# A change to a kernel

A Trainium2 kernel in raw Bass. Each change is traced through the code before it is run; then its result is given, and at the end why.

## The inputs

The reference program's inputs, by name, type and shape:

~~~text
dense_ctx: float32 [512, 16]
ids: int32 [512, 39]
tbl_0: float32 [12500, 16]
tbl_1: float32 [1000, 16]
tbl_2: float32 [1000, 16]
tbl_3: float32 [125000, 16]
tbl_4: float32 [125000, 16]
tbl_5: float32 [12500, 16]
tbl_6: float32 [12500, 16]
tbl_7: float32 [1250, 16]
tbl_8: float32 [125000, 16]
tbl_9: float32 [12500, 16]
tbl_10: float32 [12500, 16]
tbl_11: float32 [12500, 16]
tbl_12: float32 [1250, 16]
tbl_13: float32 [125000, 16]
tbl_14: float32 [1250, 16]
tbl_15: float32 [1000, 16]
tbl_16: float32 [1000, 16]
tbl_17: float32 [125000, 16]
tbl_18: float32 [1000, 16]
tbl_19: float32 [12500, 16]
tbl_20: float32 [1000, 16]
tbl_21: float32 [1250, 16]
tbl_22: float32 [1250, 16]
tbl_23: float32 [1000, 16]
tbl_24: float32 [12500, 16]
tbl_25: float32 [125000, 16]
tbl_26: float32 [125000, 16]
tbl_27: float32 [125000, 16]
tbl_28: float32 [1250, 16]
tbl_29: float32 [1000, 16]
tbl_30: float32 [12500, 16]
tbl_31: float32 [12500, 16]
tbl_32: float32 [1000, 16]
tbl_33: float32 [1000, 16]
tbl_34: float32 [1250, 16]
tbl_35: float32 [1250, 16]
tbl_36: float32 [12500, 16]
tbl_37: float32 [1000, 16]
tbl_38: float32 [12500, 16]
W_top1: float32 [272, 512]
b_top1: float32 [512]
W_top2: float32 [512, 256]
b_top2: float32 [256]
W_top3: float32 [256, 1]
L0_rec_W0: float32 [1521, 128]
L0_rec_W1: float32 [4992, 128]
~~~

## The kernel

This version passes the check below.

~~~python
import numpy as np
import concourse.bass as bass
from concourse import mybir
from contextlib import ExitStack
FIELDS, DIM, BATCH, CIN = 39, 16, 512, 128
TILE = 128
TILES = BATCH // TILE
CHUNKS = 4
CB = TILE // CHUNKS
COLS = CB * DIM
SHIFTS = 3
KT = 7
SPLIT = [3, 4, 5]
EARLY = 2
PE_ORDER = [k for k in range(KT) if k not in SPLIT] + SPLIT
ROWS = SHIFTS * FIELDS
LAST_ROWS = 2 * FIELDS
PERIODIC = ROWS + KT - 1
GB = 128 // DIM
GROUPS = CB // GB
QUARTERS = 4
CTX, H1, H2 = 16, 512, 256
VOCAB = [12500, 1000, 1000, 125000, 125000, 12500, 12500, 1250, 125000, 12500, 12500, 12500, 1250, 125000, 1250, 1000,
         1000, 125000, 1000, 12500, 1000, 1250, 1250, 1000, 12500, 125000, 125000, 125000, 1250, 1000, 12500, 12500,
         1000, 1000, 1250, 1250, 12500, 1000, 12500]
SMALL_ROWS = 125
SMALL_VOCABS = (1000, 1250)
ORDER = sorted(range(FIELDS), key=lambda f: VOCAB[f])
OF_VOCAB = [VOCAB.count(v) for v in SMALL_VOCABS]
SMALL = sum(OF_VOCAB)
ROWS_EACH = [v // SMALL_ROWS for v in SMALL_VOCABS]
TABLE_ROWS = sum(n * r for n, r in zip(OF_VOCAB, ROWS_EACH))
VOCAB_ROWS = [slice(0, OF_VOCAB[0] * ROWS_EACH[0]), slice(OF_VOCAB[0] * ROWS_EACH[0], TABLE_ROWS)]
PARTS = 3
NEXT = 10
SMALL_BANKS = [(0, 10), (10, SMALL)]
W1_FIRST = KT * COLS // CIN
H1T, H2T = H1 // 128, H2 // 128
def dlrm_tower(nc, tables, ids, small_ids, small_tables, row_ids, ctx_t, w0_pq, w0_qp, w1, wt1, bt1, wt2, bt2, wt3, ident_c, diag_c, out):
    fp32, i32, bf16, fp16 = mybir.dt.float32, mybir.dt.int32, mybir.dt.bfloat16, mybir.dt.float16
    fp32r = mybir.dt.float32r
    ALU, ACT, AX = mybir.AluOpType, mybir.ActivationFunctionType, mybir.AxisListType
    ctx = ExitStack()
    with ctx:
        def sb(name, shape, dt=fp32):
            return ctx.enter_context(nc.sbuf_tensor(name, shape, dt))
        def sb_over(name, tensor_at, shape, dt):
            return nc.alloc_sbuf_tensor_at(name, shape, dt, offset=tensor_at)
        def sem(name):
            return ctx.enter_context(nc.semaphore(name))
        def sems(name, n):
            return [sem(f"{name}{i}") for i in range(n)]
        ids_sb = sb("ids_sb", [TILE, TILES, FIELDS], i32)
        emb = sb("emb", [TILE, TILES, FIELDS, DIM])
        emb_wrap = sb("emb_wrap", [TILE, PERIODIC, DIM])
        periodic = sb("periodic", [PERIODIC, CHUNKS, CB, DIM])
        left = sb("left", [ROWS, CHUNKS, CB, DIM])
        pairs_at = nc.sbuf_base
        pairs = sb("pairs", [128, CHUNKS, KT, COLS])
        w0_at = nc.sbuf_base
        w0_sb = sb("w0_sb", [ROWS, KT, CIN])
        z_high = sb("z_high", [ROWS, len(SPLIT), COLS], fp32r)
        z_low = sb_over("z_low", pairs_at, [128, CHUNKS, KT, COLS], fp32r)
        w0_high = sb("w0_high", [ROWS, len(SPLIT), CIN], fp32r)
        w0_low = sb_over("w0_low", w0_at, [ROWS, KT, CIN], fp32r)
        x1 = sb("x1", [CIN, 2, CB, DIM])
        x1_t = sb("x1_t", [128, 2, GROUPS, CIN])
        x0_diag = sb("x0_diag", [128, 2, GROUPS, FIELDS + 1, GB])
        g_sb = sb("g_sb", [CIN, FIELDS + 1, BATCH])
        wt3_sb = sb("wt3_sb", [128, H2T])
        bt1_sb = sb("bt1_sb", [128, H1T])
        bt2_sb = sb("bt2_sb", [128, H2T])
        ctx_part = sb("ctx_part", [128, H1T, BATCH])
        sum1 = g_sb[:, FIELDS, :]
        sum2 = x1[:, 0, :, :].rearrange("p b d -> p (b d)")
        y_sb = x1[0:1, 1, :, :].rearrange("p b d -> p (b d)")
        ident = sb("ident", [128, 128])
        diag = sb("diag", [128, GB])
        spare = pairs[:, :, :, :].rearrange("p c k n -> p (c k n)")
        w1_sb = spare[:, 0:FIELDS * CIN].rearrange("p (m o) -> p m o", m=FIELDS)
        wt1_at = FIELDS * CIN
        wt1_sb = spare[:, wt1_at:wt1_at + 2 * H1].rearrange("p (k j) -> p k j", k=2)
        wt2_at = wt1_at + 2 * H1
        wt2_sb = spare[:, wt2_at:wt2_at + H1T * H2].rearrange("p (k j) -> p k j", k=H1T)
        h1, h2 = g_sb[:, 0:H1T, :], g_sb[:, H1T:H1T + H2T, :]
        stage = g_sb[:, :, :].rearrange("p m b -> p (m b)")
        w0_stage = stage[0:ROWS, 0:2 * KT * CIN]
        at = 2 * KT * CIN
        table = stage[:, at:at + TABLE_ROWS * DIM].rearrange("p (r d) -> p r d", d=DIM)
        at += TABLE_ROWS * DIM
        parts = stage[:, at:at + TABLE_ROWS * DIM * PARTS // 2].bitcast(bf16).rearrange("p (r n d) -> p r n d", n=PARTS, d=DIM)
        at += TABLE_ROWS * DIM * PARTS // 2
        ids_all = stage[:, at:at + (SMALL + NEXT) * TILE].bitcast(i32)
        at += (SMALL + NEXT) * TILE
        ids_16 = stage[:, at:at + (SMALL + NEXT) * TILE // 2].bitcast(fp16)
        at += (SMALL + NEXT) * TILE // 2
        rest = stage[:, at:at + TABLE_ROWS * DIM].rearrange("p (r d) -> p r d", d=DIM)
        one_hot_next = stage[:, at:at + NEXT * ROWS_EACH[0] * TILE // 2].bitcast(bf16).rearrange("p (r b) -> p r b", b=TILE)
        one_hot = spare[:, 0:TABLE_ROWS * TILE // 2].bitcast(bf16).rearrange("p (r b) -> p r b", b=TILE)
        at += NEXT * ROWS_EACH[0] * TILE // 2
        wt1_ctx = stage[0:CTX, at:at + H1]
        ctx_sb = x1[0:CTX, 0, :, :].rearrange("p b d -> p (b d)")
        row_of = sb("row_of", [128, len(SMALL_VOCABS), max(ROWS_EACH)])
        bank = [ctx.enter_context(nc.psum_tensor(f"bank{i}", [128, 512], fp32)) for i in range(8)]
        ps_in, ps_x1, ps_x1t, ps_x0t = bank[0:4], bank[4:6], bank[6], bank[7]
        ps_g = ps_in
        ps_picked = [ps_in[0], ps_in[1], ps_x1[0]]
        ps_ctx = [ps_in[2], ps_x1[1], ps_x1t, ps_x0t]
        ps_l2, ps_h1, ps_h2, ps_y = ps_x1t, [ps_x1[0], ps_x1[1], ps_x0t, ps_in[0]], ps_in[1:3], ps_in[3]
        s_ids = sem("s_ids")
        s_small_ids = sem("s_small_ids")
        s_tables = sems("s_tables", len(SMALL_VOCABS))
        s_next_ids = sem("s_next_ids")
        s_ids_16 = sem("s_ids_16")
        s_parts = sems("s_parts", len(SMALL_VOCABS))
        s_one_hot = sems("s_one_hot", len(SMALL_VOCABS))
        s_one_hot_next = sem("s_one_hot_next")
        s_picked = sems("s_picked", 3)
        s_small = sem("s_small")
        s_ones = sem("s_ones")
        s_rows = sems("s_rows", TILES)
        s_gathered = sem("s_gathered")
        s_consts = sem("s_consts")
        s_w0 = sem("s_w0")
        s_w1, s_mlp = sem("s_w1"), sem("s_mlp")
        s_ctx = sem("s_ctx")
        s_ctx_mm, s_ctx_part = sem("s_ctx_mm"), sem("s_ctx_part")
        s_w0_sum = sem("s_w0_sum")
        s_wrap = sem("s_wrap")
        s_in_t = sems("s_in_t", QUARTERS)
        s_periodic = sems("s_periodic", QUARTERS)
        s_left = sems("s_left", CHUNKS)
        s_shift = [sems(f"s_shift{c}_", KT) for c in range(CHUNKS)]
        s_z = sems("s_z", CHUNKS)
        s_z_high = sem("s_z_high")
        s_z_low = sems("s_z_low", CHUNKS)
        s_w0_high = sem("s_w0_high")
        s_l1 = sems("s_l1", CHUNKS)
        s_x1 = sems("s_x1", 2)
        s_xt = sem("s_xt")
        s_x1_t = sem("s_x1_t")
        s_diag = sem("s_diag")
        s_g = sems("s_g", GROUPS)
        s_g_sb = sems("s_g_sb", GROUPS)
        s_l2, s_sum2 = sem("s_l2"), sem("s_sum2")
        s_h1, s_h1_sum, s_h1_sb = sem("s_h1"), sem("s_h1_sum"), sem("s_h1_sb")
        s_h2, s_h2_sb = sem("s_h2"), sem("s_h2_sb")
        s_y, s_y_sb, s_out = sem("s_y"), sem("s_y_sb"), sem("s_out")
        block = ctx.enter_context(nc.Block())
        def before(t, c):
            return 2 * t + c // 2
        def gathered_from(t):
            return (SMALL, NEXT)[t] if t < 2 else 0
        @block.sync
        def _(sp):
            sp.dma_start(ids_sb[:, :, :], ids.rearrange("(t p) f -> p t f", p=TILE)).then_inc(s_ids, 16)
            sp.dma_start(row_of[:, :, :], row_ids).then_inc(s_small_ids, 16)
            mine = SMALL * TILE
            sp.dma_start(ids_all[:, 0:mine], small_ids[:, 0:mine].broadcast_to([128, mine])).then_inc(s_small_ids, 16)
            for v, rows in enumerate(VOCAB_ROWS):
                sp.dma_start(table[:, rows, :], small_tables.rearrange("p (r d) -> p r d", d=DIM)[:, rows, :]).then_inc(s_tables[v], 16)
            sp.dma_start(ids_all[:, mine:], small_ids[:, mine:].broadcast_to([128, NEXT * TILE])).then_inc(s_next_ids, 16)
            sp.dma_start(ctx_sb, ctx_t).then_inc(s_ctx, 16)
            sp.dma_start(wt1_ctx, wt1[2 * CIN:, :]).then_inc(s_ctx, 16)
            sp.dma_start(ident[:, :], ident_c).then_inc(s_consts, 16)
            sp.dma_start(diag[:, :], diag_c).then_inc(s_consts, 16)
            half = KT * CIN
            sp.dma_start(w0_stage[:, 0:half], w0_pq).then_inc(s_w0, 16)
            sp.dma_start(w0_stage[:, half:2 * half], w0_qp).then_inc(s_w0, 16)
            def replicas(t, first):
                transposed = 1 if first else sp.to_reg(t + 1)
                used = None if first else sp.to_reg(t)
                read = [None if first else sp.to_reg(CHUNKS * (t - 1) + c + 1) for c in range(CHUNKS)]
                for c in range(CHUNKS):
                    if c == 0:
                        for q in range(QUARTERS):
                            sp.wait_ge(s_periodic[q], transposed)
                    if not first:
                        sp.wait_ge(s_xt, read[c])
                    for j in range(SHIFTS):
                        start = (FIELDS - KT * j) % FIELDS
                        sp.dma_start(left[j * FIELDS:(j + 1) * FIELDS, c, :, :],
                                     periodic[start:start + FIELDS, c, :, :]).then_inc(s_left[c], 16)
                    if not first:
                        sp.wait_ge(s_l1[c], used)
                    for k in range(1, KT):
                        sp.dma_start(pairs[0:ROWS, c, k, :],
                                     periodic[k:k + ROWS, c, :, :].rearrange("p b d -> p (b d)")).then_inc(s_shift[c][k], 16)
            replicas(0, True)
            with sp.Fori(1, TILES) as t:
                replicas(t, False)
            w1_src = w1.rearrange("(m n) o -> n m o", n=CIN)
            sp.wait_ge(s_l1[0], TILES)
            sp.dma_start(w1_sb[:, 0:W1_FIRST, :], w1_src[:, 0:W1_FIRST, :]).then_inc(s_w1, 16)
            sp.wait_ge(s_l1[1], TILES)
            sp.dma_start(w1_sb[:, W1_FIRST:, :], w1_src[:, W1_FIRST:, :]).then_inc(s_w1, 16)
            sp.dma_start(wt1_sb, wt1[0:2 * CIN, :].rearrange("(k p) j -> p k j", p=CIN)).then_inc(s_mlp, 16)
            sp.dma_start(wt2_sb, wt2.rearrange("(k p) j -> p k j", p=128)).then_inc(s_mlp, 16)
            sp.dma_start(wt3_sb[:, :], wt3).then_inc(s_mlp, 16)
            sp.dma_start(bt1_sb[:, :], bt1).then_inc(s_mlp, 16)
            sp.dma_start(bt2_sb[:, :], bt2).then_inc(s_mlp, 16)
            sp.wait_ge(s_y_sb, 1)
            sp.dma_start(out.rearrange("b o -> o b"), y_sb).then_inc(s_out, 16)
            sp.wait_ge(s_out, 16)
        @block.gpsimd
        def _(pool):
            pool.wait_ge(s_ids, 16)
            for t in range(TILES):
                for f in range(gathered_from(t), FIELDS):
                    pool.indirect_dma_start(
                        out=emb[:, t, f, :], out_offset=None, in_=tables[f],
                        in_offset=bass.IndirectOffsetOnAxis(ap=ids_sb[:, t, f:f + 1], axis=0),
                    ).then_inc(s_rows[t], 16)
                    if t >= 2 and f == 3:
                        pool.wait_ge(s_rows[t - 1], 16 * (FIELDS - gathered_from(t - 1)))
                        pool.sem_inc(s_gathered, 1)
            pool.wait_ge(s_rows[TILES - 1], 16 * FIELDS)
            pool.sem_inc(s_gathered, 1)
        @block.vector
        def _(dve):
            def wrap(t, first):
                src = emb[:, bass.ds(t, 1), :, :].rearrange("p a f d -> p (a f) d")
                dve.wait_ge(s_small, 2 if first else 3)
                if not first:
                    dve.wait_ge(s_gathered, t)
                    for q in range(QUARTERS):
                        dve.wait_ge(s_in_t[q], t)
                ready = SMALL if first else FIELDS
                for r in range(0, PERIODIC, FIELDS):
                    n = min(ready, PERIODIC - r)
                    nc.vector.tensor_copy(emb_wrap[:, r:r + n, :], src[:, 0:n, :]).then_inc(s_wrap, 1)
                if first:
                    dve.wait_ge(s_rows[0], 16 * (FIELDS - SMALL))
                    for r in range(0, ROWS, FIELDS):
                        nc.vector.tensor_copy(emb_wrap[:, r + SMALL:r + FIELDS, :], src[:, SMALL:, :]).then_inc(s_wrap, 1)
            def products(t, c, first, tiles=range(KT)):
                a = left[:, c, :, :].rearrange("p b d -> p (b d)")
                for k in tiles:
                    z = b = pairs[0:ROWS, c, k, :]
                    if k == 0:
                        dve.wait_ge(s_left[c], 16 * SHIFTS * (t + 1))
                        if not first:
                            dve.wait_ge(s_l1[c], t)
                        b = periodic[0:ROWS, c, :, :].rearrange("p b d -> p (b d)")
                    else:
                        dve.wait_ge(s_shift[c][k], 16 * (t + 1))
                    nc.vector.tensor_tensor(z, b, a, ALU.mult).then_inc(s_z[c], 1)
            def low_parts(t, c):
                for i, k in enumerate(SPLIT):
                    dve.wait_ge(s_z_high, len(SPLIT) * (CHUNKS * t + c) + i + 1)
                    nc.vector.tensor_tensor(z_low[0:ROWS, c, k, :], pairs[0:ROWS, c, k, :], z_high[:, i, :].bitcast(fp32),
                                            ALU.subtract).then_inc(s_z_low[c], 1)
            def diagonal(t, c, first):
                n = CHUNKS * t + c
                dve.wait_ge(s_xt, n + 1)
                if not first or c >= 2:
                    for g in range(GROUPS):
                        dve.wait_ge(s_g[g], n - 1)
                src = ps_x0t[:, 0:GROUPS * FIELDS].rearrange("p (g m) -> p g m", g=GROUPS)
                nc.vector.tensor_tensor(
                    x0_diag[:, c % 2, :, 0:FIELDS, :],
                    src[:, :, :, None].broadcast_to([128, GROUPS, FIELDS, GB]),
                    diag[:, None, None, :].broadcast_to([128, GROUPS, FIELDS, GB]), ALU.mult).then_inc(s_diag, 1)
            dve.wait_ge(s_small_ids, 32)
            mine = SMALL * TILE
            nc.vector.tensor_copy(ids_16[:, 0:mine], ids_all[:, 0:mine]).then_inc(s_ids_16, 1)
            dve.wait_ge(s_ids_16, 1)
            def compares(v):
                f0, rows = sum(OF_VOCAB[:v]), VOCAB_ROWS[v].start
                for r in range(ROWS_EACH[v]):
                    n = OF_VOCAB[v]
                    nc.vector.tensor_scalar(
                        one_hot[:, rows + r * n:rows + (r + 1) * n, :].rearrange("p f b -> p (f b)"),
                        ids_16[:, f0 * TILE:(f0 + n) * TILE], row_of[:, v, r:r + 1], None,
                        ALU.is_equal).then_inc(s_one_hot[v], 1)
            def subtract_part(v, n):
                rows = VOCAB_ROWS[v]
                src, dst = (table[:, rows, :], rest[:, rows, :]) if n == 0 else (rest[:, rows, :], parts[:, rows, 2, :])
                dve.wait_ge(s_parts[v], 2 * n + 1)
                nc.vector.tensor_tensor(dst, src, parts[:, rows, n, :], ALU.subtract).then_inc(s_parts[v], 1)
            def sum_parts(q):
                dve.wait_ge(s_picked[q], 1)
                t, (f0, f1) = (0, SMALL_BANKS[q]) if q < 2 else (1, (0, NEXT))
                nc.vector.tensor_reduce(
                    emb[:, t, f0:f1, :],
                    ps_picked[q][:, 0:(f1 - f0) * PARTS * DIM].rearrange("p (f n d) -> p f d n", n=PARTS, d=DIM),
                    axis=AX.X, op=ALU.add).then_inc(s_small, 1)
            compares(0)
            subtract_part(0, 0)
            subtract_part(1, 0)
            subtract_part(0, 1)
            compares(1)
            subtract_part(1, 1)
            sum_parts(0)
            dve.wait_ge(s_w0, 32)
            half = KT * CIN
            nc.vector.tensor_tensor(w0_sb[:, :, :].rearrange("p k o -> p (k o)"), w0_stage[:, 0:half],
                                    w0_stage[:, half:2 * half], ALU.add).then_inc(s_w0_sum, 1)
            dve.wait_ge(s_consts, 32)
            for s in range(2):
                nc.vector.tensor_copy(x0_diag[:, s, :, FIELDS, :],
                                      diag[:, None, :].broadcast_to([128, GROUPS, GB])).then_inc(s_ones, 1)
            dve.wait_ge(s_next_ids, 16)
            nc.vector.tensor_copy(ids_16[:, mine:], ids_all[:, mine:]).then_inc(s_ids_16, 1)
            sum_parts(1)
            wrap(0, True)
            dve.wait_ge(s_ids_16, 2)
            for v in range(2):
                dve.wait_ge(s_parts[v], 4)
            for r in range(ROWS_EACH[0]):
                nc.vector.tensor_scalar(
                    one_hot_next[:, r * NEXT:(r + 1) * NEXT, :].rearrange("p f b -> p (f b)"),
                    ids_16[:, mine:], row_of[:, 0, r:r + 1], None, ALU.is_equal).then_inc(s_one_hot_next, 1)
            sum_parts(2)
            dve.wait_ge(s_w0_high, 1)
            nc.vector.tensor_tensor(w0_low[:, SPLIT[0]:SPLIT[-1] + 1, :], w0_sb[:, SPLIT[0]:SPLIT[-1] + 1, :],
                                    w0_high[:, :, :].bitcast(fp32), ALU.subtract).then_inc(s_w0_sum, 1)
            def tile(t, first=False, last=False):
                if first:
                    low_parts(t, 1)
                    products(t, 2, first)
                    low_parts(t, 2)
                    diagonal(t, 0, first)
                    products(t, 3, first)
                else:
                    low_parts(t, 0)
                    products(t, 2, first)
                    low_parts(t, 1)
                    products(t, 3, first)
                    low_parts(t, 2)
                    diagonal(t, 0, first)
                if not last:
                    wrap(t + 1, False)
                diagonal(t, 1, first)
                low_parts(t, 3)
                if not last:
                    products(t + 1, 0, False, range(EARLY))
                diagonal(t, 2, first)
                if not last:
                    products(t + 1, 0, False, range(EARLY, KT))
                diagonal(t, 3, first)
                if not last:
                    products(t + 1, 1, False)
            products(0, 0, True)
            low_parts(0, 0)
            products(0, 1, True)
            tile(0, first=True)
            with dve.Fori(1, TILES - 1) as t:
                tile(t)
            tile(TILES - 1, last=True)
            for j in range(H1T):
                dve.wait_ge(s_h1, j + 1)
                nc.vector.tensor_tensor(ctx_part[:, j, :], ps_h1[j][:, :], ctx_part[:, j, :], ALU.add).then_inc(s_h1_sum, 1)
        @block.scalar
        def _(act):
            def periodic_copy(t, q, first):
                act.wait_ge(s_in_t[q], t + 1)
                if q == 0 and not first:
                    for c in range(CHUNKS):
                        act.wait_ge(s_z[c], KT * t)
                dst = periodic[:, :, :, 4 * q:4 * q + 4].rearrange("p c b d -> p d (c b)")
                src = ps_in[q][0:PERIODIC, :].rearrange("p (d b) -> p d b", d=4)
                nc.scalar.copy(dst, src).then_inc(s_periodic[q], 1)
            def high_parts(t, c, first):
                for i, k in enumerate(SPLIT):
                    act.wait_ge(s_z[c], KT * t + k + 1)
                    if i == 0 and c > 0:
                        act.wait_ge(s_l1[c - 1], t + 1)
                    elif i == 0 and not first:
                        act.wait_ge(s_l1[CHUNKS - 1], t)
                    nc.scalar.copy(z_high[:, i, :], pairs[0:ROWS, c, k, :]).then_inc(s_z_high, 1)
            def x1_copy(t, c, first):
                s, n = c % 2, CHUNKS * t + c
                act.wait_ge(s_l1[c], t + 1)
                if not first or c >= 2:
                    act.wait_ge(s_xt, n - 1)
                nc.scalar.copy(x1[:, s, :, :].rearrange("p b d -> p (b d)"), ps_x1[s][:, :]).then_inc(s_x1[s], 1)
            def x1_t_copy(t, c, first):
                n = CHUNKS * t + c
                act.wait_ge(s_xt, n + 1)
                if not first or c >= 2:
                    for g in range(GROUPS):
                        act.wait_ge(s_g[g], n - 1)
                nc.scalar.copy(x1_t[:, c % 2, :, :].rearrange("p g n -> p (g n)"), ps_x1t[:, :]).then_inc(s_x1_t, 1)
            def g_copy(t, c):
                for g in range(GROUPS):
                    act.wait_ge(s_g[g], CHUNKS * t + c + 1)
                    col = t * TILE + c * CB + g * GB
                    nc.scalar.copy(g_sb[:, :, bass.ds(col, GB)],
                                   ps_g[g][:, 0:(FIELDS + 1) * GB].rearrange("p (m b) -> p m b", b=GB)
                                   ).then_inc(s_g_sb[g], 1)
            for n, src in enumerate((table, rest)):
                for v, rows in enumerate(VOCAB_ROWS):
                    if n == 0:
                        act.wait_ge(s_tables[v], 16)
                    else:
                        act.wait_ge(s_parts[v], 2)
                    nc.scalar.copy(parts[:, rows, n, :], src[:, rows, :]).then_inc(s_parts[v], 1)
            for j in range(H1T):
                if j == 2:
                    act.wait_ge(s_w0_sum, 1)
                    nc.scalar.copy(w0_high[:, :, :], w0_sb[:, SPLIT[0]:SPLIT[-1] + 1, :]).then_inc(s_w0_high, 1)
                act.wait_ge(s_ctx_mm, j + 1)
                nc.scalar.copy(ctx_part[:, j, :], ps_ctx[j][:, :]).then_inc(s_ctx_part, 1)
            for q in range(QUARTERS):
                periodic_copy(0, q, True)
            act.wait_ge(s_w0_sum, 1)
            def tile(t, first=False, last=False):
                high_parts(t, 0, first)
                high_parts(t, 1, first)
                x1_copy(t, 0, first)
                high_parts(t, 2, first)
                x1_copy(t, 1, first)
                x1_t_copy(t, 0, first)
                x1_copy(t, 2, first)
                x1_t_copy(t, 1, first)
                g_copy(t, 0)
                if not last:
                    for q in range(QUARTERS):
                        periodic_copy(t + 1, q, False)
                high_parts(t, 3, first)
                x1_copy(t, 3, first)
                x1_t_copy(t, 2, first)
                g_copy(t, 1)
                x1_t_copy(t, 3, first)
                g_copy(t, 2)
                g_copy(t, 3)
            tile(0, first=True)
            with act.Fori(1, TILES - 1) as t:
                tile(t)
            tile(TILES - 1, last=True)
            act.wait_ge(s_l2, 1)
            nc.scalar.copy(sum2, ps_l2[:, :]).then_inc(s_sum2, 1)
            for j in range(H1T):
                act.wait_ge(s_h1_sum, j + 1)
                nc.scalar.activation(h1[:, j, :], ctx_part[:, j, :], ACT.Relu,
                                     bias=bt1_sb[:, j:j + 1]).then_inc(s_h1_sb, 1)
            for j in range(H2T):
                act.wait_ge(s_h2, j + 1)
                nc.scalar.activation(h2[:, j, :], ps_h2[j][:, :], ACT.Relu,
                                     bias=bt2_sb[:, j:j + 1]).then_inc(s_h2_sb, 1)
            act.wait_ge(s_y, 1)
            nc.scalar.copy(y_sb, ps_y[0:1, :]).then_inc(s_y_sb, 1)
        @block.tensor
        def _(pe):
            def inputs_t(t, first):
                pe.wait_ge(s_wrap, 4 * t + 7)
                for q in range(QUARTERS):
                    if not first:
                        pe.wait_ge(s_g_sb[q], CHUNKS * (t - 1) + 1)
                    for i in range(4):
                        last = nc.tensor.transpose(ps_in[q][0:PERIODIC, i * TILE:(i + 1) * TILE],
                                                   emb_wrap[:, :, 4 * q + i], ident[:, :])
                    last.then_inc(s_in_t[q], 1)
            def layer1(t, c, first):
                s = c % 2
                if not first or c >= 2:
                    pe.wait_ge(s_x1[s], before(t, c))
                for k in PE_ORDER:
                    rows = ROWS if k < KT - 1 else LAST_ROWS
                    w, z = w0_sb[0:rows, k, :], pairs[0:rows, c, k, :]
                    if k not in SPLIT:
                        pe.wait_ge(s_z[c], KT * t + k + 1)
                        last = nc.tensor.matmul(ps_x1[s][:, :], w, z, start=k == 0, stop=k == PE_ORDER[-1])
                        continue
                    i = SPLIT.index(k)
                    pe.wait_ge(s_z_low[c], len(SPLIT) * t + i + 1)
                    w_high, w_low = w0_high[:, i, :], w0_low[:, k, :]
                    high, low = z_high[:, i, :], z_low[0:ROWS, c, k, :]
                    nc.tensor.matmul(ps_x1[s][:, :], w_low, high, start=False, stop=False)
                    nc.tensor.matmul(ps_x1[s][:, :], w_high, low, start=False, stop=False)
                    last = nc.tensor.matmul(ps_x1[s][:, :], w_high, high, start=False, stop=k == PE_ORDER[-1])
                last.then_inc(s_l1[c], 1)
            def chunk_t(t, c, first):
                n = CHUNKS * t + c
                pe.wait_ge(s_x1[c % 2], before(t, c) + 1)
                if not first or c >= 1:
                    pe.wait_ge(s_x1_t, n)
                    pe.wait_ge(s_diag, n)
                for g in range(GROUPS):
                    rows = slice(g * GB, (g + 1) * GB)
                    nc.tensor.transpose(ps_x1t[:, g * CIN:(g + 1) * CIN],
                                        x1[:, c % 2, rows, :].rearrange("p b d -> p (b d)"), ident[:, :])
                for g in range(GROUPS):
                    rows = slice(g * GB, (g + 1) * GB)
                    last = nc.tensor.transpose(ps_x0t[:, g * FIELDS:(g + 1) * FIELDS],
                                               left[0:FIELDS, c, rows, :].rearrange("p b d -> p (b d)"),
                                               ident[0:FIELDS, 0:FIELDS])
                last.then_inc(s_xt, 1)
            def g_products(t, c, first, last=False):
                n = CHUNKS * t + c
                pe.wait_ge(s_x1_t, n + 1)
                pe.wait_ge(s_diag, n + 1)
                for g in range(GROUPS):
                    if not first or c >= 1:
                        pe.wait_ge(s_g_sb[g], n)
                    pe.wait_ge(s_periodic[g], t + 1 if c == 0 or last else t + 2)
                    nc.tensor.matmul(ps_g[g][:, 0:(FIELDS + 1) * GB], x1_t[:, c % 2, g, :],
                                     x0_diag[:, c % 2, g, :, :].rearrange("p m b -> p (m b)"),
                                     start=True, stop=True).then_inc(s_g[g], 1)
            f = 0
            for v, (fields, rows) in enumerate(zip(OF_VOCAB, ROWS_EACH)):
                pe.wait_ge(s_one_hot[v], rows)
                pe.wait_ge(s_parts[v], 4)
                for i in range(fields):
                    q = int(f >= SMALL_BANKS[1][0])
                    at = (f - SMALL_BANKS[q][0]) * PARTS * DIM
                    for r in range(rows):
                        last = nc.tensor.matmul(ps_picked[q][:, at:at + PARTS * DIM],
                                                one_hot[:, VOCAB_ROWS[v].start + r * fields + i, :],
                                                parts[:, VOCAB_ROWS[v].start + i * rows + r, :, :].rearrange("p n d -> p (n d)"),
                                                start=r == 0, stop=r == rows - 1)
                    f += 1
                    if f == SMALL_BANKS[q][1]:
                        last.then_inc(s_picked[q], 1)
                if v == 0:
                    pe.wait_ge(s_ctx, 32)
                for j in (2 * v, 2 * v + 1):
                    nc.tensor.matmul(ps_ctx[j][:, :], wt1_ctx[:, j * 128:(j + 1) * 128], ctx_sb,
                                     start=True, stop=True).then_inc(s_ctx_mm, 1)
            pe.wait_ge(s_consts, 32)
            pe.wait_ge(s_ctx_part, 1)
            inputs_t(0, True)
            pe.wait_ge(s_one_hot_next, ROWS_EACH[0])
            for i in range(NEXT):
                for r in range(ROWS_EACH[0]):
                    last = nc.tensor.matmul(ps_picked[2][:, i * PARTS * DIM:(i + 1) * PARTS * DIM],
                                            one_hot_next[:, r * NEXT + i, :],
                                            parts[:, i * ROWS_EACH[0] + r, :, :].rearrange("p n d -> p (n d)"),
                                            start=r == 0, stop=r == ROWS_EACH[0] - 1)
            last.then_inc(s_picked[2], 1)
            pe.wait_ge(s_w0_sum, 2)
            pe.wait_ge(s_ones, 2)
            pe.wait_ge(s_ctx_part, H1T)
            pe.wait_ge(s_small, 3)
            def tile(t, first=False, last=False):
                layer1(t, 0, first)
                layer1(t, 1, first)
                chunk_t(t, 0, first)
                layer1(t, 2, first)
                chunk_t(t, 1, first)
                g_products(t, 0, first)
                if not last:
                    inputs_t(t + 1, False)
                layer1(t, 3, first)
                chunk_t(t, 2, first)
                g_products(t, 1, first, last)
                chunk_t(t, 3, first)
                g_products(t, 2, first, last)
                g_products(t, 3, first, last)
            tile(0, first=True)
            with pe.Fori(1, TILES - 1) as t:
                tile(t)
            tile(TILES - 1, last=True)
            pe.wait_ge(s_w1, 32)
            before_last = slice(0, (TILES - 1) * TILE)
            last_tile = slice((TILES - 1) * TILE, BATCH)
            for g in range(GROUPS):
                pe.wait_ge(s_g_sb[g], CHUNKS * (TILES - 1))
            nc.tensor.matmul(ps_l2[:, before_last], w1_sb[:, 0, :], g_sb[:, 0, before_last], start=True, stop=False)
            for g in range(GROUPS):
                pe.wait_ge(s_g_sb[g], CHUNKS * TILES)
            nc.tensor.matmul(ps_l2[:, last_tile], w1_sb[:, 0, :], g_sb[:, 0, last_tile], start=False, stop=False)
            for m in range(1, FIELDS):
                last = nc.tensor.matmul(ps_l2[:, :], w1_sb[:, m, :], g_sb[:, m, :], start=False, stop=m == FIELDS - 1)
            last.then_inc(s_l2, 1)
            pe.wait_ge(s_mlp, 16 * 5)
            for j in range(H1T):
                cols = slice(j * 128, (j + 1) * 128)
                nc.tensor.matmul(ps_h1[j][:, :], wt1_sb[:, 0, cols], sum1, start=True, stop=False)
            pe.wait_ge(s_sum2, 1)
            for j in range(H1T):
                cols = slice(j * 128, (j + 1) * 128)
                nc.tensor.matmul(ps_h1[j][:, :], wt1_sb[:, 1, cols], sum2, start=False, stop=True).then_inc(s_h1, 1)
            for j in range(H2T):
                for k in range(H1T):
                    if j == 0:
                        pe.wait_ge(s_h1_sb, k + 1)
                    last = nc.tensor.matmul(ps_h2[j][:, :], wt2_sb[:, k, j * 128:(j + 1) * 128], h1[:, k, :],
                                            start=k == 0, stop=k == H1T - 1)
                last.then_inc(s_h2, 1)
            for j in range(H2T):
                pe.wait_ge(s_h2_sb, j + 1)
                last = nc.tensor.matmul(ps_y[0:1, :], wt3_sb[:, j:j + 1], h2[:, j, :], start=j == 0, stop=j == H2T - 1)
            last.then_inc(s_y, 1)
def kernel(**inputs):
    import concourse.bacc as bacc
    from concourse.bass_utils import run_bass_kernel_spmd
    a = {k: np.ascontiguousarray(v) for k, v in inputs.items()}
    order = np.array(ORDER)
    small = [a[f"tbl_{f}"].reshape(SMALL_ROWS, -1) for f in ORDER[:SMALL]]
    small_tables = np.zeros((128, TABLE_ROWS * DIM), np.float32)
    small_tables[:SMALL_ROWS] = np.concatenate(small, axis=1)
    r = np.arange(max(ROWS_EACH))
    row_ids = np.stack([np.arange(128)[:, None] * n + r for n in ROWS_EACH], axis=1).astype(np.float32)
    j, n, k = np.meshgrid(np.arange(SHIFTS), np.arange(FIELDS), np.arange(KT), indexing="ij")
    p, q = (n - KT * j) % FIELDS, (n + k) % FIELDS
    w0 = a["L0_rec_W0"]
    p, q = order[p], order[q]
    w0_pq = w0[p * FIELDS + q].reshape(ROWS, KT * CIN)
    w0_qp = np.where((p != q)[..., None], w0[q * FIELDS + p], np.float32(0)).reshape(ROWS, KT * CIN)
    arrays = {f"tbl_{f}": a[f"tbl_{f}"] for f in range(FIELDS)}
    w1 = a["L0_rec_W1"].reshape(FIELDS, CIN, CIN)[order].reshape(FIELDS * CIN, CIN)
    ids = np.ascontiguousarray(a["ids"][:, order])
    arrays |= {
        "ids": ids, "small_ids": np.concatenate([ids[:TILE, :SMALL].T, ids[TILE:2 * TILE, :NEXT].T]).reshape(1, -1),
        "small_tables": small_tables, "row_ids": row_ids, "ctx_t": np.ascontiguousarray(a["dense_ctx"].T), "w0_pq": w0_pq, "w0_qp": w0_qp,
        "w1": w1, "wt1": a["W_top1"], "bt1": np.ascontiguousarray(a["b_top1"].reshape(H1T, 128).T),
        "wt2": a["W_top2"], "bt2": np.ascontiguousarray(a["b_top2"].reshape(H2T, 128).T),
        "wt3": np.ascontiguousarray(a["W_top3"].reshape(H2T, 128).T),
        "ident_c": np.eye(128, dtype=np.float32),
        "diag_c": (np.arange(128)[:, None] // DIM == np.arange(GB)).astype(np.float32),
    }
    nc = bacc.Bacc("TRN2", target_bir_lowering=False, num_devices=1)
    aps = {name: nc.dram_tensor(name, x.shape, mybir.dt.from_np(x.dtype), kind="ExternalInput").ap()
           for name, x in arrays.items()}
    out = nc.dram_tensor("out", (BATCH, 1), mybir.dt.float32, kind="ExternalOutput").ap()
    tables = [aps.pop(f"tbl_{f}") for f in ORDER]
    dlrm_tower(nc, tables, out=out, **aps)
    r = run_bass_kernel_spmd(nc, [arrays], core_ids=[0])
    return r.results[0]["out"]
~~~

## The check

Each version is built for the chip and then run in the instruction-level simulator with its race detector on. The run must end, and the outputs must be finite and agree with the reference within bounds. A version can fail by a data race, a semaphore race, a deadlock, NaN or inf, wrong values, a read of memory that it has not written, or a refusal by the build. The simulator fills memory that was never written with NaN and refuses most reads of bytes that still belong to an earlier tile.

## Change 1, to the kernel above

~~~diff
--- before.py
+++ after.py
@@ -32,8 +32,9 @@
 TABLE_ROWS = sum(n * r for n, r in zip(OF_VOCAB, ROWS_EACH))
 VOCAB_ROWS = [slice(0, OF_VOCAB[0] * ROWS_EACH[0]), slice(OF_VOCAB[0] * ROWS_EACH[0], TABLE_ROWS)]
 PARTS = 3
-NEXT = 10
-SMALL_BANKS = [(0, 10), (10, SMALL)]
+NEXT_OF = [11, 5]
+NEXT = sum(NEXT_OF)
+PICKED = [(0, 0, 10), (0, 10, SMALL), (1, 0, NEXT // 2), (1, NEXT // 2, NEXT)]
 W1_FIRST = KT * COLS // CIN
 H1T, H2T = H1 // 128, H2 // 128
 def dlrm_tower(nc, tables, ids, small_ids, small_tables, row_ids, ctx_t, w0_pq, w0_qp, w1, wt1, bt1, wt2, bt2, wt3, ident_c, diag_c, out):
@@ -54,7 +55,7 @@
         emb = sb("emb", [TILE, TILES, FIELDS, DIM])
         emb_wrap = sb("emb_wrap", [TILE, PERIODIC, DIM])
         periodic = sb("periodic", [PERIODIC, CHUNKS, CB, DIM])
-        left = sb("left", [ROWS, CHUNKS, CB, DIM])
+        left = sb("left", [128, CHUNKS, CB, DIM])
         pairs_at = nc.sbuf_base
         pairs = sb("pairs", [128, CHUNKS, KT, COLS])
         w0_at = nc.sbuf_base
@@ -90,22 +91,27 @@
         at += TABLE_ROWS * DIM
         parts = stage[:, at:at + TABLE_ROWS * DIM * PARTS // 2].bitcast(bf16).rearrange("p (r n d) -> p r n d", n=PARTS, d=DIM)
         at += TABLE_ROWS * DIM * PARTS // 2
-        ids_all = stage[:, at:at + (SMALL + NEXT) * TILE].bitcast(i32)
-        at += (SMALL + NEXT) * TILE
-        ids_16 = stage[:, at:at + (SMALL + NEXT) * TILE // 2].bitcast(fp16)
-        at += (SMALL + NEXT) * TILE // 2
+        ids_all = [stage[:, at:at + SMALL * TILE].bitcast(i32),
+                   left[:, :, :, :].rearrange("p c b d -> p (c b d)")[:, 0:NEXT * TILE].bitcast(i32)]
+        at += SMALL * TILE
+        ids_16 = [stage[:, at:at + SMALL * TILE // 2].bitcast(fp16),
+                  x1_t[:, :, :, :].rearrange("p s g n -> p (s g n)")[:, 0:NEXT * TILE // 2].bitcast(fp16)]
+        at += SMALL * TILE // 2
         rest = stage[:, at:at + TABLE_ROWS * DIM].rearrange("p (r d) -> p r d", d=DIM)
-        one_hot_next = stage[:, at:at + NEXT * ROWS_EACH[0] * TILE // 2].bitcast(bf16).rearrange("p (r b) -> p r b", b=TILE)
-        one_hot = spare[:, 0:TABLE_ROWS * TILE // 2].bitcast(bf16).rearrange("p (r b) -> p r b", b=TILE)
-        at += NEXT * ROWS_EACH[0] * TILE // 2
+        def one_hots(memory, at, v, fields):
+            n = ROWS_EACH[v] * fields * TILE // 2
+            return memory[:, at:at + n].bitcast(bf16).rearrange("p (r f b) -> p r f b", r=ROWS_EACH[v], b=TILE)
+        one_hot = [[one_hots(spare, 0, 0, OF_VOCAB[0]), one_hots(spare, VOCAB_ROWS[0].stop * TILE // 2, 1, OF_VOCAB[1])],
+                   [one_hots(stage, at, 0, NEXT_OF[0]), one_hots(spare, (CHUNKS - 1) * KT * COLS, 1, NEXT_OF[1])]]
+        at += NEXT_OF[0] * ROWS_EACH[0] * TILE // 2
         wt1_ctx = stage[0:CTX, at:at + H1]
         ctx_sb = x1[0:CTX, 0, :, :].rearrange("p b d -> p (b d)")
         row_of = sb("row_of", [128, len(SMALL_VOCABS), max(ROWS_EACH)])
         bank = [ctx.enter_context(nc.psum_tensor(f"bank{i}", [128, 512], fp32)) for i in range(8)]
         ps_in, ps_x1, ps_x1t, ps_x0t = bank[0:4], bank[4:6], bank[6], bank[7]
         ps_g = ps_in
-        ps_picked = [ps_in[0], ps_in[1], ps_x1[0]]
-        ps_ctx = [ps_in[2], ps_x1[1], ps_x1t, ps_x0t]
+        ps_picked = [ps_in[0], ps_in[1], ps_x1[0], ps_x1[1]]
+        ps_ctx = [ps_in[2], ps_in[3], ps_x1t, ps_x0t]
         ps_l2, ps_h1, ps_h2, ps_y = ps_x1t, [ps_x1[0], ps_x1[1], ps_x0t, ps_in[0]], ps_in[1:3], ps_in[3]
         s_ids = sem("s_ids")
         s_small_ids = sem("s_small_ids")
@@ -113,9 +119,8 @@
         s_next_ids = sem("s_next_ids")
         s_ids_16 = sem("s_ids_16")
         s_parts = sems("s_parts", len(SMALL_VOCABS))
-        s_one_hot = sems("s_one_hot", len(SMALL_VOCABS))
-        s_one_hot_next = sem("s_one_hot_next")
-        s_picked = sems("s_picked", 3)
+        s_one_hot = [sems(f"s_one_hot{t}_", len(SMALL_VOCABS)) for t in range(2)]
+        s_picked = sems("s_picked", len(PICKED))
         s_small = sem("s_small")
         s_ones = sem("s_ones")
         s_rows = sems("s_rows", TILES)
@@ -156,10 +161,10 @@
             sp.dma_start(ids_sb[:, :, :], ids.rearrange("(t p) f -> p t f", p=TILE)).then_inc(s_ids, 16)
             sp.dma_start(row_of[:, :, :], row_ids).then_inc(s_small_ids, 16)
             mine = SMALL * TILE
-            sp.dma_start(ids_all[:, 0:mine], small_ids[:, 0:mine].broadcast_to([128, mine])).then_inc(s_small_ids, 16)
+            sp.dma_start(ids_all[0], small_ids[:, 0:mine].broadcast_to([128, mine])).then_inc(s_small_ids, 16)
             for v, rows in enumerate(VOCAB_ROWS):
                 sp.dma_start(table[:, rows, :], small_tables.rearrange("p (r d) -> p r d", d=DIM)[:, rows, :]).then_inc(s_tables[v], 16)
-            sp.dma_start(ids_all[:, mine:], small_ids[:, mine:].broadcast_to([128, NEXT * TILE])).then_inc(s_next_ids, 16)
+            sp.dma_start(ids_all[1], small_ids[:, mine:].broadcast_to([128, NEXT * TILE])).then_inc(s_next_ids, 16)
             sp.dma_start(ctx_sb, ctx_t).then_inc(s_ctx, 16)
             sp.dma_start(wt1_ctx, wt1[2 * CIN:, :]).then_inc(s_ctx, 16)
             sp.dma_start(ident[:, :], ident_c).then_inc(s_consts, 16)
@@ -183,6 +188,8 @@
                                      periodic[start:start + FIELDS, c, :, :]).then_inc(s_left[c], 16)
                     if not first:
                         sp.wait_ge(s_l1[c], used)
+                    elif c == CHUNKS - 1:
+                        sp.wait_ge(s_picked[3], 1)
                     for k in range(1, KT):
                         sp.dma_start(pairs[0:ROWS, c, k, :],
                                      periodic[k:k + ROWS, c, :, :].rearrange("p b d -> p (b d)")).then_inc(s_shift[c][k], 16)
@@ -220,7 +227,7 @@
         def _(dve):
             def wrap(t, first):
                 src = emb[:, bass.ds(t, 1), :, :].rearrange("p a f d -> p (a f) d")
-                dve.wait_ge(s_small, 2 if first else 3)
+                dve.wait_ge(s_small, 2 if first else 4)
                 if not first:
                     dve.wait_ge(s_gathered, t)
                     for q in range(QUARTERS):
@@ -234,7 +241,7 @@
                     for r in range(0, ROWS, FIELDS):
                         nc.vector.tensor_copy(emb_wrap[:, r + SMALL:r + FIELDS, :], src[:, SMALL:, :]).then_inc(s_wrap, 1)
             def products(t, c, first, tiles=range(KT)):
-                a = left[:, c, :, :].rearrange("p b d -> p (b d)")
+                a = left[0:ROWS, c, :, :].rearrange("p b d -> p (b d)")
                 for k in tiles:
                     z = b = pairs[0:ROWS, c, k, :]
                     if k == 0:
@@ -262,17 +269,16 @@
                     src[:, :, :, None].broadcast_to([128, GROUPS, FIELDS, GB]),
                     diag[:, None, None, :].broadcast_to([128, GROUPS, FIELDS, GB]), ALU.mult).then_inc(s_diag, 1)
             dve.wait_ge(s_small_ids, 32)
-            mine = SMALL * TILE
-            nc.vector.tensor_copy(ids_16[:, 0:mine], ids_all[:, 0:mine]).then_inc(s_ids_16, 1)
+            nc.vector.tensor_copy(ids_16[0], ids_all[0]).then_inc(s_ids_16, 1)
             dve.wait_ge(s_ids_16, 1)
-            def compares(v):
-                f0, rows = sum(OF_VOCAB[:v]), VOCAB_ROWS[v].start
+            def compares(t, v):
+                n = (OF_VOCAB, NEXT_OF)[t][v]
+                f0 = v * OF_VOCAB[0]
                 for r in range(ROWS_EACH[v]):
-                    n = OF_VOCAB[v]
                     nc.vector.tensor_scalar(
-                        one_hot[:, rows + r * n:rows + (r + 1) * n, :].rearrange("p f b -> p (f b)"),
-                        ids_16[:, f0 * TILE:(f0 + n) * TILE], row_of[:, v, r:r + 1], None,
-                        ALU.is_equal).then_inc(s_one_hot[v], 1)
+                        one_hot[t][v][:, r, :, :].rearrange("p f b -> p (f b)"),
+                        ids_16[t][:, f0 * TILE:(f0 + n) * TILE], row_of[:, v, r:r + 1], None,
+                        ALU.is_equal).then_inc(s_one_hot[t][v], 1)
             def subtract_part(v, n):
                 rows = VOCAB_ROWS[v]
                 src, dst = (table[:, rows, :], rest[:, rows, :]) if n == 0 else (rest[:, rows, :], parts[:, rows, 2, :])
@@ -280,16 +286,16 @@
                 nc.vector.tensor_tensor(dst, src, parts[:, rows, n, :], ALU.subtract).then_inc(s_parts[v], 1)
             def sum_parts(q):
                 dve.wait_ge(s_picked[q], 1)
-                t, (f0, f1) = (0, SMALL_BANKS[q]) if q < 2 else (1, (0, NEXT))
+                t, f0, f1 = PICKED[q]
                 nc.vector.tensor_reduce(
                     emb[:, t, f0:f1, :],
                     ps_picked[q][:, 0:(f1 - f0) * PARTS * DIM].rearrange("p (f n d) -> p f d n", n=PARTS, d=DIM),
                     axis=AX.X, op=ALU.add).then_inc(s_small, 1)
-            compares(0)
+            compares(0, 0)
             subtract_part(0, 0)
             subtract_part(1, 0)
             subtract_part(0, 1)
-            compares(1)
+            compares(0, 1)
             subtract_part(1, 1)
             sum_parts(0)
             dve.wait_ge(s_w0, 32)
@@ -301,16 +307,14 @@
                 nc.vector.tensor_copy(x0_diag[:, s, :, FIELDS, :],
                                       diag[:, None, :].broadcast_to([128, GROUPS, GB])).then_inc(s_ones, 1)
             dve.wait_ge(s_next_ids, 16)
-            nc.vector.tensor_copy(ids_16[:, mine:], ids_all[:, mine:]).then_inc(s_ids_16, 1)
+            nc.vector.tensor_copy(ids_16[1], ids_all[1]).then_inc(s_ids_16, 1)
             sum_parts(1)
             wrap(0, True)
             dve.wait_ge(s_ids_16, 2)
             for v in range(2):
                 dve.wait_ge(s_parts[v], 4)
-            for r in range(ROWS_EACH[0]):
-                nc.vector.tensor_scalar(
-                    one_hot_next[:, r * NEXT:(r + 1) * NEXT, :].rearrange("p f b -> p (f b)"),
-                    ids_16[:, mine:], row_of[:, 0, r:r + 1], None, ALU.is_equal).then_inc(s_one_hot_next, 1)
+            compares(1, 0)
+            compares(1, 1)
             sum_parts(2)
             dve.wait_ge(s_w0_high, 1)
             nc.vector.tensor_tensor(w0_low[:, SPLIT[0]:SPLIT[-1] + 1, :], w0_sb[:, SPLIT[0]:SPLIT[-1] + 1, :],
@@ -337,11 +341,13 @@
                     products(t + 1, 0, False, range(EARLY))
                 diagonal(t, 2, first)
                 if not last:
-                    products(t + 1, 0, False, range(EARLY, KT))
+                    products(t + 1, 0, False, range(EARLY, EARLY + 3))
                 diagonal(t, 3, first)
                 if not last:
+                    products(t + 1, 0, False, range(EARLY + 3, KT))
                     products(t + 1, 1, False)
             products(0, 0, True)
+            sum_parts(3)
             low_parts(0, 0)
             products(0, 1, True)
             tile(0, first=True)
@@ -498,43 +504,39 @@
                     nc.tensor.matmul(ps_g[g][:, 0:(FIELDS + 1) * GB], x1_t[:, c % 2, g, :],
                                      x0_diag[:, c % 2, g, :, :].rearrange("p m b -> p (m b)"),
                                      start=True, stop=True).then_inc(s_g[g], 1)
-            f = 0
-            for v, (fields, rows) in enumerate(zip(OF_VOCAB, ROWS_EACH)):
-                pe.wait_ge(s_one_hot[v], rows)
+            def pick(t, v):
+                f0, rows = v * OF_VOCAB[0], ROWS_EACH[v]
+                pe.wait_ge(s_one_hot[t][v], rows)
                 pe.wait_ge(s_parts[v], 4)
-                for i in range(fields):
-                    q = int(f >= SMALL_BANKS[1][0])
-                    at = (f - SMALL_BANKS[q][0]) * PARTS * DIM
+                for i in range((OF_VOCAB, NEXT_OF)[t][v]):
+                    q = [q for q, (tile, first, end) in enumerate(PICKED) if tile == t and first <= f0 + i < end][0]
+                    at = (f0 + i - PICKED[q][1]) * PARTS * DIM
                     for r in range(rows):
-                        last = nc.tensor.matmul(ps_picked[q][:, at:at + PARTS * DIM],
-                                                one_hot[:, VOCAB_ROWS[v].start + r * fields + i, :],
+                        last = nc.tensor.matmul(ps_picked[q][:, at:at + PARTS * DIM], one_hot[t][v][:, r, i, :],
                                                 parts[:, VOCAB_ROWS[v].start + i * rows + r, :, :].rearrange("p n d -> p (n d)"),
                                                 start=r == 0, stop=r == rows - 1)
-                    f += 1
-                    if f == SMALL_BANKS[q][1]:
+                    if f0 + i + 1 == PICKED[q][2]:
                         last.then_inc(s_picked[q], 1)
+            for v in range(2):
+                pick(0, v)
                 if v == 0:
                     pe.wait_ge(s_ctx, 32)
                 for j in (2 * v, 2 * v + 1):
                     nc.tensor.matmul(ps_ctx[j][:, :], wt1_ctx[:, j * 128:(j + 1) * 128], ctx_sb,
                                      start=True, stop=True).then_inc(s_ctx_mm, 1)
             pe.wait_ge(s_consts, 32)
-            pe.wait_ge(s_ctx_part, 1)
+            pe.wait_ge(s_ctx_part, 2)
             inputs_t(0, True)
-            pe.wait_ge(s_one_hot_next, ROWS_EACH[0])
-            for i in range(NEXT):
-                for r in range(ROWS_EACH[0]):
-                    last = nc.tensor.matmul(ps_picked[2][:, i * PARTS * DIM:(i + 1) * PARTS * DIM],
-                                            one_hot_next[:, r * NEXT + i, :],
-                                            parts[:, i * ROWS_EACH[0] + r, :, :].rearrange("p n d -> p (n d)"),
-                                            start=r == 0, stop=r == ROWS_EACH[0] - 1)
-            last.then_inc(s_picked[2], 1)
+            for v in range(2):
+                pick(1, v)
             pe.wait_ge(s_w0_sum, 2)
             pe.wait_ge(s_ones, 2)
             pe.wait_ge(s_ctx_part, H1T)
             pe.wait_ge(s_small, 3)
             def tile(t, first=False, last=False):
                 layer1(t, 0, first)
+                if first:
+                    pe.wait_ge(s_small, 4)
                 layer1(t, 1, first)
                 chunk_t(t, 0, first)
                 layer1(t, 2, first)
~~~

### Trace

1. Hunks in order.
 - Constants: `NEXT_OF = [11, 5]`, `NEXT` 16, and `PICKED` replaces `SMALL_BANKS`.
 - `left` grows to 128 partitions.
 - `ids_all` and `ids_16` become lists; tile 1's parts lie over `left` and `x1_t`.
 - `one_hot[t][v]` are four views; tile 1's v=1 view lies in `spare`.
 - `ps_picked` gains `ps_x1[1]`; `ps_ctx[1]` moves to `ps_in[3]`.
 - Semaphores: `s_one_hot` is 2x2 and `s_picked` has four.
 - SP: a wait on `s_picked[3]` before the first tile's chunk 3 shifts.
 - DVE: `s_small` 4, `compares(t, v)`, `sum_parts(3)`, and `products(t+1, 0)` cut again.
 - PE: `pick(t, v)`, `s_ctx_part` 2, and `s_small` 4 before `layer1(0, 1)`.

2. Constants. Counting VOCAB gives eleven tables of 1000 (3+5+3) and eight of 1250 (3+3+2). So SMALL = 19, ROWS_EACH = [8, 10], TABLE_ROWS = 88+80 = 168, and PICKED = (0,0,10), (0,10,19), (1,0,8), (1,8,16). NEXT_OF[0] = 11 equals OF_VOCAB[0], so `f0 = v * OF_VOCAB[0]` is right for both tiles. PSUM columns are at most 10*48 = 480 and, for tile 1, 8*48 = 384, below 512.

3. Stage layout, in fp32 words per partition of 40*512 = 20480. w0_stage ends at 1792, table at 4480, parts at 8512, ids_all[0] at 8512+2432 = 10944, and ids_16[0] at 12160. `rest` is 12160..14848. one_hot[1][0] is 12160 + 11*8*64 = 17792, and wt1_ctx ends at 18304. It fits. `rest` shares bytes with one_hot[1][0], as its users must be finished. DVE waits `s_parts[v]` 4 for both v before `compares(1, 0)`. The four increments are ACT n=0, DVE, ACT n=1, DVE, so every read of `rest` is over.

4. Does ids_all[1] fit in `left`? 16*128 = 2048 words, and `left` has 4*32*16 = 2048. Exactly. It needs all 128 partitions, hence the new first dimension; a free size is reserved on all partitions, so no space is added. `products` now slices `left[0:ROWS, ...]`, matching the 117 rows of z. PE's `left[0:FIELDS, ...]` still holds.

5. Can SP's replicas overwrite `left` before DVE has read the ids? The reader is `tensor_copy(ids_16[1], ids_all[1])` after `s_next_ids` 16. SP writes `left` after `s_periodic[q]` 1, from ACT after `s_in_t`, from PE after `s_wrap` 7. The seven wrap copies (four for 0,39,78,117 and three more) stand after that tensor_copy on DVE. The ordering thus rests on one VectorE stream finishing in order; the Trainium skill (PSUM page) calls the VectorE queue strict FIFO. Also `sum_parts(1)` lies after the copy, and `wrap(0)` waits for its completion (`s_small` 2). A next op starts after the earlier one's pipe has drained unless it is not held, and even then the copy's reads precede those of a later op. The chain then runs through three other engines. The old DMA write into `left` is covered by `s_next_ids`. This holds, with the thinnest support of any.

6. ids_16[1] over `x1_t`: 16*128/2 = 1024 words, and x1_t has 2*4*128 = 1024. It is read by `compares(1, *)` after `s_ids_16` 2. The first overwrite is ACT's `x1_t_copy(0, 0)` after `s_xt` 1, which PE raises in `chunk_t(0, 0)` behind both `pick(1, v)` waits: `s_one_hot[1][0]` 8 and `s_one_hot[1][1]` 10. All eighteen compares are counted, so that is closed by counts. fp16 holds ids below 1250 exactly.

7. one_hot in `spare`. one_hot[0][0] is 0..5632 and one_hot[0][1] starts at 88*64 = 5632 and ends at 10752. one_hot[1][1] starts at 3*7*512 = 10752 and runs 5*10*64 = 3200 to 13952, below 14336. No overlap with tile 0's. It is chunk 3 of `pairs` and of `z_low`. Writers of chunk 3:
 - SP shifts k=1..6 for c=3 wait `s_picked[3]` 1 in the first pass.
 - DVE `products(0, 3)` k=0 comes after `sum_parts(3)`, which waits `s_picked[3]`.
 - `low_parts(0, 3)` is later still.
 SP shifts for c=0..2 touch below 10752 and follow tile 0's picks through `inputs_t`. No writer gets in early.

8. `pick` by hand. t=0, v=0: i=0..9 go to q=0, with the increment at 10; i=10 goes to q=1 at column 0. v=1: f0=11, fields 11..18 go to q=1 from column 48, with the increment at 19. t=1, v=0: i=0..7 to q=2, increment at 8; i=8..10 to q=3 columns 0..96. v=1: fields 11..15 to columns 144..336, increment at 16. Each column group starts with its own `start=r == 0`. Could that clearing of the bank's bits spoil a neighbour? Each group is finished before the next starts, and only bits are cleared, so finished data stays. `parts` rows are 88 + i*10 + r, the layout of the table. Its bytes are overwritten only by `g_copy`, behind PE's later work.

9. PSUM banks. ctx j=0,1 use banks 2,3; ACT copies them out and `s_ctx_part` 2 comes before `inputs_t(0)` writes them. ACT's `s_w0_sum` wait stands at j=2, so it does not block the two. Banks 0 and 1 are read by `sum_parts(0)` and `(1)`, before wrap. Picks for tile 1 write banks 4 and 5, now free of ctx. `layer1(0, 0)` on bank 4 follows `s_small` 3, and `layer1(0, 1)` on bank 5 follows `s_small` 4. While PE writes bank 4, DVE reads only bank 5. No collision.

10. Start-up cycle? DVE: compares(1,0), compares(1,1), sum_parts(2), w0_low, products(0,0), sum_parts(3). PE: inputs_t, pick(1,0), pick(1,1), then `s_w0_sum` 2 and `s_small` 3. `s_picked[3]` needs the compares and parts, behind `inputs_t`. SP's chunk 0 shifts come before its new wait, so `products(0, 0)` is fed. PE's `s_small` 4 needs sum_parts(3), which needs products(0,0), which needs no PE output of layer1. It closes.

11. Tile 1's gathers start at f=16, and the wait is 16*(39-16) = 368 on `s_rows[1]`, derived from `gathered_from`. Fields 0..7 and 8..15 of emb come from `sum_parts(2)` and `(3)`; `wrap(1)` waits `s_small` 4. Host `small_ids` uses the same NEXT, giving 35*128 ids.

12. The products cut: 0,1 / 2,3,4 / diagonal(t,3) / 5,6. The union is still 0..6 in order, so `s_z[0]` counts hold. Diagonal(t,3) needs `s_xt` 4t+4 and `s_g` 4t+2; PE reaches them from products(t,3) and low_parts(t,3), already issued. ACT needs next-tile products first in `high_parts(t+1, 0)`, after `g_copy(t, 3)`. For t=0, 1 and 2 alike no cycle arises; the last tile skips them.

13. Weighing. Semaphores grow by two. Views are dense, with bitcasts on fp32 slices as elsewhere; the compares' operands are SBUF fp16, an fp32 pointer scalar and bf16 output. No fault was found. The riskiest access is SP's rewrite of `left` over ids_all[1], closed by `pe.wait_ge(s_wrap, 4 * t + 7)` behind the copy in DVE order. The forecast is that it passes.

Verdict before the run: it passes the check (chance of passing: 87 in 100).

### Result

The version passed the check.

## Why change 1 passed

A near version failed with a data race:

~~~text
RaceCondition: Single-core race (core 0)
WRITE(pairs) without proper synchronization with prior op READ(pairs) which is PE instruction #279, but this WRITE is only synchronized with PE instructions through #188. The current op is SDMA packets on HWDGE queue of SP (qSPDynamicHW) engines 0,1,2,3,4,5,6,7,8,9,10,11,12 (#42 on engine 0).
Prior Instruction I-1813 :  PE Matmult out=[dt.float32@bank5_set+144:[[512, 128], [1, 48]]] in=[dt.bfloat16@g_sb_set+13280:[[40960, 128], [1, 48]], dt.bfloat16@pairs_set+22784:[[28672, 128], [1, 128]]] start_tensor_calc=False stop_tensor_calc=False tile_size=(128, 128) tile_position=(0, 0) 
[cut]
~~~

From that version to this one:

~~~diff
--- before.py
+++ after.py
@@ -189,4 +189,6 @@
                     if not first:
                         sp.wait_ge(s_l1[c], used)
+                    elif c == CHUNKS - 1:
+                        sp.wait_ge(s_picked[3], 1)
                     for k in range(1, KT):
                         sp.dma_start(pairs[0:ROWS, c, k, :],
~~~

The place most easily broken is chunk 3 of `pairs`. Tile 1's one-hot rows for the 1250-row tables start there, at word `(CHUNKS - 1) * KT * COLS` = 10752, and run 3200 words to 13952. PE reads them in `pick(1, 1)`, after `inputs_t(0, True)`. SP's first-pass shifts depend only on `inputs_t` and ACT's `s_periodic`, so `s_periodic` says nothing about tile 1's picks.

`sp.wait_ge(s_picked[3], 1)` closes that gap. The increment sits on the last matmul of the last pick, and the Trainium skill says matmuls complete in program order.

The near version lacks only that wait. Its message names a PE read at bf16 element 22784 of `pairs`. That is word 11392, which is 21504 + 2*5*128 elements: r = 2, i = 0. Output column 144 = 3*48 in bank 5 and parts element 13280 = 8960 + 90*48 agree with field 11. Word 11392 lies in chunk 3, k = 1 (11264 to 11776), which an SP shift writes. The message says the write was ordered only through PE #188, while the read is #279. The 13 engines listed fit 117 partitions.

The deciding rule, that a write must be ordered after the last read of its bytes, comes from the message. DVE's k = 0 write is covered separately by `sum_parts(3)`.

The trace in hindsight. The forecast was right. Step 7 decided it: it placed tile 1's one-hots at 10752 to 13952 and listed the chunk 3 writers, each behind `s_picked[3]`. The near run confirms that the SP wait is needed. Step 13 ranked the reuse of `left` as riskiest; the near failure came in `pairs` instead, at the place closed in step 7. The pass settles, for the simulator, the doubts over `left`, `x1_t`, banks 4 and 5 and the start-up order. For the chip these are not run; the order in step 5 rests on VectorE's in-order queue.

To carry over. When scratch data is placed in a buffer whose first-pass DMA writes used to need no wait, check that each such writer is ordered after the last reader of the scratch; a wait on the producer of the data it copies is enough only where that producer itself follows the last reader.
